# A change to a kernel

A Trainium2 kernel in raw Bass. Each change is traced through the code before it is run; then its result is given, and at the end why.

## The inputs

From the reference program:

~~~python
kernel_name = 'mk_vit_tower_d1_tok_img1024_r4_e7ac50'
~~~

The reference program's inputs, by name, type and shape:

~~~text
x: float32 [4, 1, 1024, 256]
L0_tok_W1: float32 [256, 128]
L0_tok_b1: float32 [128]
L0_tok_W2: float32 [128, 1]
L0_tok_b2: float32 [1]
L0_attn_ln1_g: float32 [256]
L0_attn_ln1_b: float32 [256]
L0_attn_ln2_g: float32 [256]
L0_attn_ln2_b: float32 [256]
L0_attn_att_mix_k: float32 [1, 1, 256]
L0_attn_att_mix_v: float32 [1, 1, 256]
L0_attn_att_mix_r: float32 [1, 1, 256]
L0_attn_time_decay: float32 [256]
L0_attn_time_first: float32 [256]
L0_attn_Wk: float32 [256, 256]
L0_attn_Wv: float32 [256, 256]
L0_attn_Wr: float32 [256, 256]
L0_attn_Wo: float32 [256, 256]
L0_attn_ffn_mix_k: float32 [1, 1, 256]
L0_attn_ffn_mix_r: float32 [1, 1, 256]
L0_attn_Wk_ffn: float32 [1024, 256]
L0_attn_Wr_ffn: float32 [256, 256]
L0_attn_Wv_ffn: float32 [256, 1024]
L0_ffn_Wg: float32 [256, 1]
L0_ffn_Wq: float32 [256, 256]
L0_ffn_Wk: float32 [256, 256]
L0_ffn_Wv: float32 [256, 256]
L0_ffn_Wo: float32 [256, 256]
~~~

## The kernel

This version passes the check below. Parts that the changes do not touch are left out, as marked.

~~~python
from contextlib import ExitStack
import numpy as np
import concourse.bass as bass
from concourse import mybir
F32 = mybir.dt.float32
F32R = mybir.dt.float32r
U32 = mybir.dt.uint32
ALU = mybir.AluOpType
ACT = mybir.ActivationFunctionType
AX = mybir.AxisListType
P = 128
B, T, C = 4, 1024, 256
NT = T // P
CH = C // P
TQ = 512
NQ = T // TQ
FFN = 1024
NF = FFN // P
H, DH = 16, 16
CAP = T // 2
KT = CAP // P
NG = 4
EPS = 1e-5
# ... lines 24 to 33 stand in the diff
    def times(self, per, k=0):
        fixed = self.plus * per + k
        return fixed if self.register is None else self.register * per + fixed
def every_batch(first_norm, iteration, eng):
    first_norm(Lap(0))
    iteration(Lap(0), None, Lap(1))
    with eng.Fori(0, B - 2) as i:
        iteration(Lap(1, i), Lap(0, i), Lap(2, i))
    iteration(Lap(B - 1), Lap(B - 2), None)
    iteration(None, Lap(B - 1), None)
def vit_tower(nc, x, vectors, tok_w1, tok_b1, tok_w2, tok_b2, w_k, w_v, w_r, w_o,
              w_kf, w_rf, w_vf, gate_w, w_q2, w_k2, w_v2, w_o2, identity, lower, out):
    nc.disable_value_cache = True
    ctx = ExitStack()
    with ctx:
        def sb(name, shape, dt=F32):
            return ctx.enter_context(nc.sbuf_tensor(name, shape, dt))
        per_batch = {}
        def sem(name, per):
            s = ctx.enter_context(nc.semaphore(name))
            per_batch[name] = per
            return (s, per)
        def upto(b, signal, k):
            return b.times(signal[1], k)
        W1 = sb("W1", [P, CH, P])
        W2 = sb("W2", [P, 1])
        B1 = sb("B1", [P, 1])
        B2 = sb("B2", [P, 1])
        WK = sb("WK", [P, CH, C])
        WV = sb("WV", [P, CH, C])
        WR = sb("WR", [P, CH, C])
        WO = sb("WO", [P, CH, C])
        WKF = sb("WKF", [P, CH, FFN])
        WRF = sb("WRF", [P, CH, C])
        WVF = sb("WVF", [P, NF, C])
        WG = sb("WG", [P, C])
        WQ2 = sb("WQ2", [P, CH, C])
        WK2 = sb("WK2", [P, CH, C])
        WV2 = sb("WV2", [P, CH, C])
        WO2 = sb("WO2", [P, NG, C])
        VEC = sb("VEC", [P, len(VECTORS), CH])
        IDN = sb("IDN", [P, P])
        LOW = sb("LOW", [P, P])
        def vec(name, c):
            i = VECTORS.index(name)
            return VEC[:, i, c:c + 1]
        with nc.sbuf_tensor("FIRST_STACKS", [P, H // 2, CAP], F32), nc.sbuf_tensor("XIN", [P, NT, C], F32) as XIN, \
                nc.sbuf_tensor("MA", [P, CH, T], F32) as MA:
            pass
        KS = sb("KS", [P, H, CAP], F32R)
        HX = sb("HX", [P, NT, C])
        XA = sb("XA", [P, NT, C])
        XN = sb("XN", [P, CH, T + 1])
        MB = sb("MB", [P, CH, T])
        KB = sb("KB", [P, CH, T])
        VR = sb("VR", [P, 2, CH, T])
        PP = sb("PP", [P, T + 1])
        EB = sb("EB", [P, CH, T])
# ... lines 92 to 132 left out
        HID = VR[:, :, :, :].rearrange("p a c t -> p (a c t)").rearrange("p (f t) -> p f t", t=TQ)
        KBT = KB[:, :, :].rearrange("p a t -> p (a t)").rearrange("p (t c) -> p t c", c=C)
        VT = VR[:, 0, :, :].rearrange("p a t -> p (a t)").rearrange("p (t c) -> p t c", c=C)
        E1, E2 = MB[:, 0, :], MB[:, 1, :]
        XT = XN[:, :, 1:T + 1]
        HT = MB[:, 0, :]
# ... lines 139 to 169 left out
        s_k = sem("k_out", 4)
        s_v = sem("v_out", 4)
# ... lines 172 to 191 left out
        s_mk = sem("mixed_k", 2)
        s_mv = sem("mixed_v", 2)
        s_mr = sem("mixed_r", 2)
# ... lines 195 to 253 left out
        emptied = ([(s_xnT, i + 1) for i in range(4)] + [(s_k, i + 1) for i in range(4)]
                   + [(s_v, i + 1) for i in range(4)] + [(s_r, i + 1) for i in range(4)]
# ... lines 256 to 261 left out
        pairs = {"kept": (s_at, 1), "q": (s_ql, 1), "k": (s_ql, 2),
# ... lines 263 to 279 left out
        LOADS = [(WK, w_k), (WV, w_v), (WR, w_r), (WO, w_o), (WKF, w_kf), (WRF, w_rf), (WVF, w_vf),
# ... lines 281 to 283 left out
        def restack(queue, eng, b, i, stored, stack, planes, carry=lambda cell: None):
# ... lines 285 to 359 left out
        def _(eng):
            def hold(cell):
                pool.tensor_tensor(HOLD[:, cell:cell + 1], HALF[:, 0:1], HALF[:, 0:1], ALU.mult)
            def power(b, dst, src, n, need, k, done):
                eng.wait_ge(need[0], upto(b, need, k))
# ... lines 365 to 414 left out
        def _(eng):
# ... lines 416 to 432 left out
            def to_channels(b, bank, src, need):
                for c in range(CH):
                    for q in range(NQ):
                        dst = bank()
                        for i in range(4):
                            t = 4 * q + i
                            if need is not None:
                                eng.wait_ge(need[0], upto(b, need, t + 1))
                            m = pe.transpose(dst[:, P * i:P * i + P], src(t, c), IDN[:, :])
                        filled(m)
            def pooling_filled(last_instruction):
                last_instruction.then_inc(s_pp2[0], 1)
            def turn_x(n, a):
                eng.wait_ge(s_x[0], upto(n, s_x, 16))
                for c in range(CH):
                    if a:
                        who, k = emptied2[c - 2]
                        eng.wait_ge(who[0], upto(a, who, k))
                    elif n.plus:
                        who = (s_hT, s_en)[c]
                        eng.wait_ge(who[0], upto(n, who, 1 - who[1]))
                    for t in range(NT):
                        m = pe.transpose(PC[:, c, t // 4, P * (t % 4):P * (t % 4) + P],
                                         XIN[:, t, P * c:P * c + P], IDN[:, :])
                    pooling_filled(m)
            def tanh_layer(n):
                eng.wait_ge(s_xT[0], upto(n, s_xT, 2))
                for q in range(NQ):
                    for c in range(CH):
                        m = pe.matmul(PC[:, 0, q, :], W1[:, c, :], XT[:, c, TQ * q:TQ * q + TQ],
                                      start=c == 0, stop=c == CH - 1)
                pooling_filled(m)
            def energies(n):
                eng.wait_ge(s_hT[0], upto(n, s_hT, 1))
                for t in range(NT):
                    m = pe.matmul(PC[:, 1, 0, t:t + 1], HT[:, P * t:P * t + P], W2[:, :], start=True, stop=True)
                pooling_filled(m)
            def gate_rows(b, a, n):
                eng.wait_ge(s_g[0], upto(b, s_g, 2))
                for q in range(2):
                    if n:
                        who = (s_hT, s_en)[q]
                        eng.wait_ge(who[0], upto(n, who, 1))
                    else:
                        who, k = emptied2[q - 2]
                        eng.wait_ge(who[0], upto(a, who, k))
                    for i in range(4):
                        t = 4 * q + i
                        m = pe.transpose(PC[:, q, 0, P * i:P * i + P], GC[:, t:t + 1].broadcast_to([P, P]), IDN[:, :])
                    m.then_inc(s_gf[0], 1)
            def norm(b):
                use, bank = ring(b, NORM_FROM)
                to_channels(b, bank, lambda t, c: VT[:, t, P * c:P * c + P], s_xn)
            def project(b, i):
                use, bank = ring(b, KVR_FROM + i)
                w, src, need = ((WK, MA, s_mk), (WV, MB, s_mv), (WR, EB, s_mr))[i // 4]
                d, q = divmod(i % 4, NQ)
                dst = bank()
                for c in range(CH):
                    eng.wait_ge(need[0], upto(b, need, c + 1))
                    m = pe.matmul(dst, w[:, c, P * d:P * d + P], src[:, c, TQ * q:TQ * q + TQ],
                                  start=c == 0, stop=c == CH - 1)
                filled(m)
            def output(b, a):
                use, bank = ring(b, MLP_FROM)
                assert MLP_FROM % 3 == KVR_FROM % 3
                for i in range(4):
                    dst = bank(a if i < 3 else None)
                    for j in range(2):
                        t = 2 * i + j
                        for d in range(CH):
                            eng.wait_ge(s_rw[0], upto(b, s_rw, d + 1))
                            m = pe.matmul(dst[:, C * j:C * j + C], KB[:, d, P * t:P * t + P], WO[:, d, :],
                                          start=d == 0, stop=d == CH - 1)
                    filled(m)
            def norm2(b):
                use, bank = ring(b, MLP_FROM + 4)
                to_channels(b, bank, lambda t, c: VT[:, t, P * c:P * c + P], s_xn2)
            def ffn_gate(b, q):
                use, bank = ring(b, FFN_FROM + 12 * q)
                for i in range(2):
                    dst = bank()
                    for j in range(2):
                        t = 4 * q + 2 * i + j
                        for c in range(CH):
                            eng.wait_ge(s_mr2[0], upto(b, s_mr2, c + 1))
                            m = pe.matmul(dst[:, C * j:C * j + C], MB[:, c, P * t:P * t + P], WRF[:, c, :],
                                          start=c == 0, stop=c == CH - 1)
                    filled(m)
            def hidden(b, q, blocks):
                use, bank = ring(b, FFN_FROM + 12 * q + 2 + blocks[0])
                for f in blocks:
                    dst = bank()
                    for c in range(CH):
                        eng.wait_ge(s_mk2[0], upto(b, s_mk2, c + 1))
                        m = pe.matmul(dst, WKF[:, c, P * f:P * f + P], MA[:, c, TQ * q:TQ * q + TQ],
                                      start=c == 0, stop=c == CH - 1)
                    filled(m)
            def hidden_products(b, q):
                use, bank = ring(b, FFN_FROM + 12 * q + 10)
                for i in range(2):
                    dst = bank()
                    for j in range(2):
                        for f in range(NF):
                            eng.wait_ge(s_hid[0], upto(b, s_hid, NF * q + f + 1))
                            t = 2 * i + j
                            m = pe.matmul(dst[:, C * j:C * j + C], HID[:, f, P * t:P * t + P], WVF[:, f, :],
                                          start=f == 0, stop=f == NF - 1)
                    filled(m)
            def pair(b, name):
# ... lines 543 to 548 left out
            def kept(b):
                dst = pair(b, "kept")
                eng.wait_ge(s_sel[0], upto(b, s_sel, 16))
                for c in range(CH):
                    for t in range(KT):
                        m = pe.transpose(dst[:, c, P * t:P * t + P], SEL[:, t, P * c:P * c + P], IDN[:, :])
                pair_filled(m)
                eng.wait_ge(s_at[0], upto(b, s_at, 1))
                for n, w in enumerate((WQ2, WK2)):
                    dst = pair(b, "qk"[n])
                    for d in range(CH):
                        for c in range(CH):
                            m = pe.matmul(dst[:, d, :], w[:, c, P * d:P * d + P], AT[:, c, :],
                                          start=c == 0, stop=c == CH - 1)
                    pair_filled(m)
                for n in range(2):
                    dst = pair(b, ("v", n))
                    for i in range(2):
                        t = 2 * n + i
                        for c in range(CH):
                            m = pe.matmul(dst[:, 0, C * i:C * i + C], AT[:, c, P * t:P * t + P],
                                          WV2[:, c, :], start=c == 0, stop=c == CH - 1)
                    pair_filled(m)
# ... lines 572 to 610 left out
                    dst = pair(b, ("exp", step, n))
                    j = 2 * g + n
                    for i in range(2):
                        m = pe.matmul(dst[:, i, :], KS[:, 2 * j + i, P * t:P * t + P], QS[:, j, :],
                                      start=True, stop=True)
                    pair_filled(m)
            def values(b, step):
                g, t = divmod(step, KT)
                if step == 0:
                    eng.wait_ge(s_vv[0], upto(b, s_vv, 2))
                eng.wait_ge(s_p[0], upto(b, s_p, 2 * step + 2))
                if t == 0:
                    eng.wait_ge(s_oT[0], upto(b, s_oT, g))
                for i in range(4):
                    probs = SLOTS[(2 * step + i // 2) % 4]
                    m = pe.matmul(PO[32 * i:32 * i + 32, :], VV[:, t, 4 * g + i, :], probs[:, i % 2, :],
                                  start=t == 0, stop=t == KT - 1, tile_position=(0, 32 * i))
                m.then_inc(s_pv[0], 1)
            def sums(b):
                for n in range(2):
                    dst = pair(b, ("sums", n))
                    for i in range(2):
                        g = 2 * n + i
                        eng.wait_ge(s_oT[0], upto(b, s_oT, g + 1))
                        for t in range(KT):
                            m = pe.transpose(dst[:, i, P * t:P * t + P], OT[:, g, P * t:P * t + P], IDN[:, :])
                    pair_filled(m)
            def inverse_sums(b):
                for n in range(2):
                    dst = pair(b, ("inverse", n))
                    eng.wait_ge(s_rw2[0], upto(b, s_rw2, n + 1))
                    for i in range(2):
                        for t in range(KT):
                            m = pe.transpose(dst[:, i, P * t:P * t + P],
                                             RWIDE[n][:, i, t, :], IDN[:, :])
                    pair_filled(m)
            def head_output(b):
                eng.wait_ge(s_on[0], upto(b, s_on, 2))
                for n in range(2):
                    dst = pair(b, ("out", n))
                    for i in range(2):
                        t = 2 * n + i
                        for g in range(NG):
                            m = pe.matmul(dst[:, 0, C * i:C * i + C], OT[:, g, P * t:P * t + P],
                                          WO2[:, g, :], start=g == 0, stop=g == NG - 1)
                    pair_filled(m)
            def first_norm(n):
                turn_x(n, None)
                tanh_layer(n)
                energies(n)
                norm(n)
                eng.wait_ge(s_w[0], ALL_LOADED)
                eng.wait_ge(s_room[0], 6)
            def iteration(b, a, n):
                if b:
                    for i in range(4):
                        project(b, i)
                if a:
                    kept(a)
                if b:
                    for i in range(4, 8):
                        project(b, i)
                for h in range(H // 2):
                    if a:
                        query_scores(a, h)
                    if b and h in R_BESIDE:
                        project(b, 8 + R_BESIDE.index(h))
                if a:
                    maxima_rows(a, b, 0)
                for step in range(NG * KT):
                    if a:
                        key_scores(a, step)
                        if step:
                            values(a, step - 1)
                        for h in BESIDE.get(step, ()):
                            later_query_scores(a, b, h)
                        if step == ROWS_STEP:
                            maxima_rows(a, b, 1)
                    if b and step == WO_STEP:
                        output(b, a)
                if a:
                    values(a, NG * KT - 1)
                    sums(a)
                if b:
                    norm2(b)
                if a:
                    inverse_sums(a)
                if b:
                    ffn_gate(b, 0)
                if a:
                    head_output(a)
                if b:
                    hidden(b, 0, range(NF))
                    hidden_products(b, 0)
                    ffn_gate(b, 1)
                if n:
                    turn_x(n, a)
                if b:
                    hidden(b, 1, range(4))
                if n:
                    tanh_layer(n)
                if b:
                    hidden(b, 1, range(4, NF))
                if n:
                    energies(n)
                if b:
                    hidden_products(b, 1)
                if b:
                    gate_rows(b, a, n)
                if n:
                    norm(n)
            eng.wait_ge(s_w0[0], FIRST_LOADED)
            eng.wait_ge(s_const[0], 3)
            every_batch(first_norm, iteration, eng)
        @block.scalar
        def _(eng):
# ... lines 727 to 761 left out
            def project_v(b):
                copy_banks(b, VR[:, 0, :, :], KVR_FROM + 4, s_v)
            def project_k(b):
                eng.wait_ge(s_scat[0], upto(b, s_scat, 0))
                copy_banks(b, KB, KVR_FROM, s_k)
            def project_r(b):
                copy_banks(b, VR[:, 1, :, :], KVR_FROM + 8, s_r)
            def r_exp(b, d):
# ... lines 770 to 773 left out
                act.activation(EE[:, :], VR[:, 1, d, :], ACT.Abs).then_inc(s_er[0], 1)
                eng.wait_ge(s_er[0], upto(b, s_er, 2 * d + 1))
                act.activation(EE[:, :], EE[:, :], ACT.Exp, scale=-1.0).then_inc(s_er[0], 1)
            def wkv_exp(b, d, i):
                buf, sign, step = ((E1, -1.0, 2), (E2, 1.0, 3), (EB[:, 0, :], 1.0, 4), (EB[:, 1, :], 1.0, 5))[i]
                eng.wait_ge(s_d[0], upto(b, s_d, 5 * d + step))
                act.activation(buf, buf, ACT.Exp, scale=sign).then_inc(s_ex[0], 1)
            def wkv_quotient(b, d, i):
                if i == 0:
                    eng.wait_ge(s_nd[0], upto(b, s_nd, 7 * d + 6))
                    act.activation(EB[:, 0, :], EB[:, 1, :], ACT.Ln).then_inc(s_y[0], 1)
                else:
                    eng.wait_ge(s_nd[0], upto(b, s_nd, 7 * d + 7))
                    act.activation(EB[:, 0, :], EB[:, 0, :], ACT.Exp).then_inc(s_y[0], 1)
# ... lines 788 to 794 left out
            def ffn_gate(b, q):
                use, bank = ring(b, FFN_FROM + 12 * q)
                LG = EB[:, :, :].rearrange("p c t -> p (c t)")[:, 2 * TQ * q:2 * TQ * q + 2 * TQ]
# ... lines 798 to 801 left out
            def log_gate(b, q):
                LG = EB[:, :, :].rearrange("p c t -> p (c t)")[:, 2 * TQ * q:2 * TQ * q + 2 * TQ]
# ... lines 804 to 827 left out
                    eng.wait_ge(s_gf[0], upto(b, s_gf, q + 1))
                    act.activation(GROWS[:, TQ * q:TQ * q + TQ], PC[:, q, 0, :], ACT.Copy).then_inc(s_grow[0], 1)
            def pair(b, name):
                u = pair_use[name]
                eng.wait_ge(s_pc[0], upto(b, s_pc, u + 1))
                return PC[:, u % 2, :, :]
            def kept(b):
                src = pair(b, "kept")
                act.activation(AT[:, :, :], src, ACT.Copy).then_inc(s_at[0], 1)
                for i in range(2):
                    src = pair(b, "qk"[i])
                    if i == 0:
                        eng.wait_ge(s_fin[0], upto(b, s_fin, 0))
                    act.activation(QHL[i][:, 0, :, :], src, ACT.Copy).then_inc(s_qh[0], 1)
                for n in range(2):
                    src = pair(b, ("v", n))
                    act.activation(VV[:, 2 * n:2 * n + 2, :, 0:DH],
                                   src[:, 0, :].rearrange("p (t h d) -> p t h d", t=2, d=DH), ACT.Copy)\
                       .then_inc(s_vv[0], 1)
            def maxima_rows(b, half):
                if half:
                    eng.wait_ge(s_pm[0], upto(b, s_pm, s_pm[1]))
                    src = PA[:, (MLP_FROM - 1) % 3, :]
                else:
                    src = pair(b, ("rows", 0))[:, 0, :]
                    eng.wait_ge(s_kw[0], upto(b, s_kw, 32))
                if half:
                    eng.wait_ge(s_mw[0], upto(b, s_mw, 16))
                act.activation(MHL[:, 0, :], src[0:8, :], ACT.Copy).then_inc(s_mh[0], 1)
            def exps(b, step):
                for n in range(2):
                    src = pair(b, ("exp", step, n))
                    if step > 1:
                        eng.wait_ge(s_pv[0], upto(b, s_pv, step - 1))
                    elif step == 0:
                        eng.wait_ge(s_qw[0], upto(b, s_qw, 32))
                    act.activation(SLOTS[(2 * step + n) % 4], src, ACT.Exp, scale=0.25).then_inc(s_p[0], 1)
                g, t = divmod(step, KT)
                if t == 0 and g > 0:
                    heads_out(b, g - 1)
            def attention_out(b):
                for n in range(2):
                    src = pair(b, ("out", n))
                    act.activation(SEL[:, 2 * n:2 * n + 2, :], src[:, 0, :].rearrange("p (t c) -> p t c", c=C),
                                   ACT.Copy).then_inc(s_o[0], 1)
            def heads_out(b, g):
                eng.wait_ge(s_pv[0], upto(b, s_pv, KT * (g + 1)))
                act.activation(OT[:, g, :], PO[:, :], ACT.Copy).then_inc(s_oT[0], 1)
            def first_norm(n):
                x_turned(n)
                tanh_layer(n)
                energies(n)
                norm(n)
            def iteration(b, a, n):
                if b:
                    project_k(b)
                if a:
                    kept(a)
                if b:
                    project_v(b)
                    act.preload_act_table_set("natural_log_exp_and_others")
                    wkv_exp(b, 0, 0)
                    wkv_exp(b, 0, 1)
                    project_r(b)
                if a:
                    maxima_rows(a, 0)
                if b:
                    r_exp(b, 0)
                    wkv_exp(b, 0, 2)
                    wkv_exp(b, 0, 3)
                for step in range(NG * KT):
                    if b:
                        if step == 1:
                            wkv_quotient(b, 0, 0)
                            r_exp(b, 1)
                        elif step == 2:
                            wkv_quotient(b, 0, 1)
                            wkv_exp(b, 1, 0)
                            wkv_exp(b, 1, 1)
                        elif step == 3:
                            wkv_exp(b, 1, 2)
                            wkv_exp(b, 1, 3)
                        elif step in (7, 8):
                            wkv_quotient(b, 1, step - 7)
                    if a:
                        exps(a, step)
                        if step == ROWS_STEP:
                            maxima_rows(a, 1)
                if a:
                    heads_out(a, NG - 1)
                if b:
                    norm2(b)
                    ffn_gate(b, 0)
                if a:
                    attention_out(a)
                if b:
                    log_gate(b, 0)
                    hidden(b, 0, range(NF))
                    ffn_gate(b, 1)
                    log_gate(b, 1)
                if n:
                    x_turned(n)
                if b:
                    hidden(b, 1, range(4))
                if n:
                    tanh_layer(n)
                if b:
                    hidden(b, 1, range(4, NF))
                if n:
                    energies(n)
                if b:
                    gate(b)
                if n:
# ... lines 941 to 945 left out
        def _(eng):
            def stats(b, src, need, per, st, mv, tiles=range(NT)):
                first, n = tiles[0], len(tiles)
                for t in tiles:
                    eng.wait_ge(need[0], upto(b, need, t // per + 1))
# ... lines 951 to 960 left out
                    use[0] += 1
                    eng.wait_ge(s_pa[0], upto(b, s_pa, u + 1))
                    return PA[:, u % 3, :]
                return use, bank
            def mixed(b, done, dst, name, c):
                dve.scalar_tensor_tensor(dst[:, c, :], EB[:, c, :], vec(name, c), XN[:, c, 0:T],
                                         ALU.mult, ALU.add).then_inc(done[0], 1)
            def pooling(b):
                eng.wait_ge(s_pp2[0], upto(b, s_pp2, 4))
                dve.tensor_scalar(EN[:, :, 0], PC[:, 1, 0, 0:NT], B2[:, :], None, ALU.add).then_inc(s_en[0], 1)
                eng.wait_ge(s_en[0], upto(b, s_en, 1))
                dve.tensor_reduce(ENM[:, :], EN[:, :, :], AX.X, ALU.max).then_inc(s_en[0], 1)
                eng.wait_ge(s_en[0], upto(b, s_en, 2))
                dve.tensor_tensor(END[:, :], EN[:, :, 0], ENM[:, :], ALU.subtract).then_inc(s_en[0], 1)
                eng.wait_ge(s_ee[0], upto(b, s_ee, 1))
                dve.tensor_reduce(ENS[:, :], ENE[:, :, :], AX.X, ALU.add).then_inc(s_pw[0], 1)
                eng.wait_ge(s_pw[0], upto(b, s_pw, 1))
                dve.reciprocal(ENR[:, :], ENS[:, :]).then_inc(s_pw[0], 1)
                eng.wait_ge(s_pw[0], upto(b, s_pw, 2))
                dve.tensor_tensor(PW[:, :], ENE[:, :, 0], ENR[:, :], ALU.mult).then_inc(s_pw[0], 1)
            def pool(b):
                eng.wait_ge(s_h2[0], upto(b, s_h2, 0))
                eng.wait_ge(s_pw[0], upto(b, s_pw, 3))
                eng.wait_ge(s_x[0], upto(b, s_x, 16))
                for t in range(NT):
                    dve.tensor_scalar(HX[:, t, :], XIN[:, t, :], PW[:, t:t + 1], None, ALU.mult).then_inc(s_h[0], 1)
            def pooled_stats(b):
                stats(b, HX, s_h, 1, s_st, MV)
                eng.wait_ge(s_st[0], upto(b, s_st, 2 * NT))
                dve.tensor_scalar(VE[:, 0:NT], MV[:, :, 1], EPS, None, ALU.add).then_inc(s_ve[0], 1)
                eng.wait_ge(s_ve[0], upto(b, s_ve, 1))
                dve.reciprocal(SCR[:, :], VE[:, 0:NT]).then_inc(s_ve[0], 1)
                eng.wait_ge(s_ve[0], upto(b, s_ve, 2))
                dve.tensor_tensor(VE[:, NT:2 * NT], MV[:, :, 1], SCR[:, :], ALU.mult).then_inc(s_ve[0], 1)
                eng.wait_ge(s_ve[0], upto(b, s_ve, 3))
                dve.tensor_scalar(VE[:, NT:2 * NT], VE[:, NT:2 * NT], EPS, None, ALU.add).then_inc(s_ve[0], 1)
            def norm(b):
                eng.wait_ge(s_rs[0], upto(b, s_rs, 1))
                dve.tensor_tensor(SCR[:, :], RS[:, 0:NT], RS[:, NT:2 * NT], ALU.mult).then_inc(s_sc[0], 1)
                eng.wait_ge(s_sc[0], upto(b, s_sc, 1))
                for t in range(NT):
                    dve.tensor_scalar(VT[:, t, :], HX[:, t, :], MV[:, t, 0:1], SCR[:, t:t + 1],
                                      ALU.subtract, ALU.mult).then_inc(s_xn[0], 1)
            def residual(b):
                for t in range(NT):
                    dve.tensor_scalar(XA[:, t, :], HX[:, t, :], MV[:, t, 0:1], RS[:, t:t + 1],
                                      ALU.subtract, ALU.mult).then_inc(s_xa[0], 1)
            def mix(b):
                for c in range(CH):
                    eng.wait_ge(s_xnT[0], upto(b, s_xnT, 2 * c + 2))
                    dve.tensor_tensor(EB[:, c, :], XN[:, c, 1:T + 1], XN[:, c, 0:T], ALU.subtract)\
                       .then_inc(s_dx[0], 1)
                for c in range(CH):
                    eng.wait_ge(s_dx[0], upto(b, s_dx, c + 1))
                    mixed(b, s_mk, MA, "mix_k", c)
            def mix_v(b):
                for c in range(CH):
                    mixed(b, s_mv, MB, "mix_v", c)
            def mix_r(b):
                for c in range(CH):
                    eng.wait_ge(s_mv[0], upto(b, s_mv, 2))
                    mixed(b, s_mr, EB, "mix_r", c)
            def wkv(b, d, steps):
                k, v, r = KB[:, d, :], VR[:, 0, d, :], VR[:, 1, d, :]
                before, now = PP[:, 0:T], PP[:, 1:T + 1]
                e1b, e2b = EB[:, 0, :], EB[:, 1, :]
                AA, BB = XN[:, 0, :], XN[:, 1, :]
                D, N = 5 * d, 7 * d
                if 0 in steps:
                    eng.wait_ge(s_k[0], upto(b, s_k, 4))
                    if d:
                        eng.wait_ge(s_d[0], upto(b, s_d, 5))
                    dve.tensor_tensor_scan(now, DECN[:, d:d + 1].broadcast_to([P, T]), k, NEG, ALU.add, ALU.max)\
                       .then_inc(s_pp[0], 1)
                if 1 in steps:
                    eng.wait_ge(s_pp[0], upto(b, s_pp, d + 1))
                    eng.wait_ge(s_v[0], upto(b, s_v, 4))
                    if d:
                        eng.wait_ge(s_nd[0], upto(b, s_nd, 5))
                    dve.scalar_tensor_tensor(E2, k, vec("first", d), before, ALU.add, ALU.subtract)\
                       .then_inc(s_d[0], 1)
                if 2 in steps:
                    eng.wait_ge(s_d[0], upto(b, s_d, D + 1))
                    dve.tensor_scalar(E1, E2, 0.0, None, ALU.max).then_inc(s_d[0], 1)
                if 3 in steps:
                    dve.tensor_scalar(E2, E2, 0.0, None, ALU.min).then_inc(s_d[0], 1)
                if 4 in steps:
                    eng.wait_ge(s_r[0], upto(b, s_r, 4))
                    eng.wait_ge(s_rw[0], upto(b, s_rw, d))
                    dve.scalar_tensor_tensor(e1b, before, DECN[:, d:d + 1], now, ALU.add, ALU.subtract)\
                       .then_inc(s_d[0], 1)
                if 5 in steps:
                    dve.tensor_tensor(e2b, k, now, ALU.subtract).then_inc(s_d[0], 1)
                if 6 in steps:
                    eng.wait_ge(s_er[0], upto(b, s_er, 2 * d + 1))
                    dve.tensor_scalar(r, r, 0.0, None, ALU.min).then_inc(s_rm[0], 1)
                if 7 in steps:
                    eng.wait_ge(s_ex[0], upto(b, s_ex, 4 * d + 4))
                    dve.tensor_tensor(V2[:, :], e2b, v, ALU.mult).then_inc(s_ev[0], 1)
                if 8 in steps:
                    dve.tensor_tensor_scan(BB[:, 1:T + 1], e1b, e2b, 0.0, ALU.mult, ALU.add).then_inc(s_ab[0], 1)
                if 9 in steps:
                    eng.wait_ge(s_ev[0], upto(b, s_ev, d + 1))
                    dve.tensor_tensor_scan(AA[:, 1:T + 1], e1b, V2[:, :], 0.0, ALU.mult, ALU.add)\
                       .then_inc(s_ab[0], 1)
                if 10 in steps:
                    eng.wait_ge(s_ex[0], upto(b, s_ex, 4 * d + 4))
                    eng.wait_ge(s_ab[0], upto(b, s_ab, 2 * d + 1))
                    dve.tensor_tensor(e2b, E1, BB[:, 0:T], ALU.mult).then_inc(s_nd[0], 1)
                if 11 in steps:
                    eng.wait_ge(s_ab[0], upto(b, s_ab, 2 * d + 2))
                    dve.tensor_tensor(V2[:, :], E1, AA[:, 0:T], ALU.mult).then_inc(s_nd[0], 1)
                if 12 in steps:
                    eng.wait_ge(s_nd[0], upto(b, s_nd, N + 1))
                    dve.tensor_tensor(e2b, e2b, E2, ALU.add).then_inc(s_nd[0], 1)
                if 13 in steps:
                    eng.wait_ge(s_nd[0], upto(b, s_nd, N + 2))
                    dve.tensor_tensor(E1, E2, v, ALU.mult).then_inc(s_nd[0], 1)
                if 14 in steps:
                    eng.wait_ge(s_nd[0], upto(b, s_nd, N + 4))
                    dve.tensor_tensor(V2[:, :], V2[:, :], E1, ALU.add).then_inc(s_nd[0], 1)
                if 15 in steps:
                    eng.wait_ge(s_er[0], upto(b, s_er, 2 * d + 2))
                    dve.scalar_tensor_tensor(e2b, EE[:, :], 1.0, e2b, ALU.add, ALU.mult).then_inc(s_nd[0], 1)
                if 16 in steps:
                    eng.wait_ge(s_y[0], upto(b, s_y, 2 * d + 1))
                    dve.tensor_tensor(e1b, r, e1b, ALU.subtract).then_inc(s_nd[0], 1)
                if 17 in steps:
                    eng.wait_ge(s_y[0], upto(b, s_y, 2 * d + 2))
                    dve.tensor_tensor(KB[:, d, :], V2[:, :], e1b, ALU.mult).then_inc(s_rw[0], 1)
            def norm2(b):
                use, bank = ring(b, MLP_FROM)
                for i in range(4):
                    src = bank()
                    pair = XA[:, 2 * i:2 * i + 2, :].rearrange("p t c -> p (t c)")
                    if i == 0:
                        eng.wait_ge(s_xa[0], upto(b, s_xa, NT))
                    dve.tensor_tensor(pair, pair, src, ALU.add).then_inc(s_x2[0], 1)
                stats(b, XA, s_x2, 2, s_st2, MV2)
                eng.wait_ge(s_st2[0], upto(b, s_st2, 2 * NT))
                dve.tensor_scalar(VE2[:, :], MV2[:, :, 1], EPS, None, ALU.add).then_inc(s_ve2[0], 1)
                eng.wait_ge(s_rs2[0], upto(b, s_rs2, 1))
                for t in range(NT):
                    dve.tensor_scalar(VT[:, t, :], XA[:, t, :], MV2[:, t, 0:1], RS2[:, t:t + 1],
                                      ALU.subtract, ALU.mult).then_inc(s_xn2[0], 1)
            def mix2(b):
                for c in range(CH):
                    eng.wait_ge(s_xn2T[0], upto(b, s_xn2T, 2 * c + 2))
                    dve.tensor_tensor(EB[:, c, :], XN[:, c, 1:T + 1], XN[:, c, 0:T], ALU.subtract)\
                       .then_inc(s_dx2[0], 1)
                for c in range(CH):
                    eng.wait_ge(s_dx2[0], upto(b, s_dx2, c + 1))
                    mixed(b, s_mr2, MB, "ffn_mix_r", c)
                for c in range(CH):
                    mixed(b, s_mk2, MA, "ffn_mix_k", c)
            def ffn_gate(b, q):
                LG = EB[:, :, :].rearrange("p c t -> p (c t)")[:, 2 * TQ * q:2 * TQ * q + 2 * TQ]
# ... lines 1118 to 1144 left out
            def router_logits(b, q):
# ... lines 1146 to 1150 left out
                for t in tiles:
# ... lines 1152 to 1154 left out
                    dve.tensor_tensor_reduce(out=EB[:, 0, 0:C], in0=KBT[:, t, :], in1=WG[:, :], scale=1.0, scalar=0.0,
# ... lines 1156 to 1164 left out
            def rank(b, half):
# ... lines 1166 to 1168 left out
                for t in tiles:
# ... lines 1170 to 1178 left out
                    dve.scalar_tensor_tensor(MA[:, 0, 0:P], rows[:, P * t:P * t + P], own, LOW[:, :],
# ... lines 1180 to 1194 left out
                dve.tensor_tensor(QHL[i][:, 1, :, :], src, QHL[i][:, 0, :, :].bitcast(F32), ALU.subtract)\
                   .then_inc(s_ql[0], 1)
            def maxima(b, h, n):
                src = pair(b, ("max", h, n))
                dve.tensor_reduce(NM[:, 2 * n:2 * n + 2, h], src, AX.X, ALU.max, negate=True)\
                   .then_inc(s_nm[0], 1)
            def later_maxima(b, h, t):
                u = 4 * (h - 8) + t
                eng.wait_ge(s_pm[0], upto(b, s_pm, u + 1))
                dve.tensor_reduce(NM[:, t, h:h + 1], PA[:, (MLP_FROM + u) % 3, :], AX.X, ALU.max, negate=True)\
                   .then_inc(s_nm[0], 1)
            def max_low(b, half):
                if half:
                    eng.wait_ge(s_pm[0], upto(b, s_pm, s_pm[1]))
                    src = PA[:, (MLP_FROM - 1) % 3, :]
                else:
                    src = pair(b, ("rows", 0))[:, 0, :]
                eng.wait_ge(s_mh[0], upto(b, s_mh, half + 1))
                dve.tensor_tensor(MHL[:, 1, :], src[0:8, :], MHL[:, 0, :].bitcast(F32), ALU.subtract)\
                   .then_inc(s_ml[0], 1)
            def inverse_sums(b):
                for n in range(2):
                    src = pair(b, ("sums", n))
                    sums = src.rearrange("p g (t i w) -> p g t i w", t=KT, i=4)[:, :, :, :, DH]
                    dve.reciprocal(RSUM[:, 2 * n:2 * n + 2, :, :].rearrange("p g t i -> p (g t) i"),
                                   sums.rearrange("p g t i -> p (g t) i")).then_inc(s_rsum[0], 1)
                for n in range(2):
                    eng.wait_ge(s_rsum[0], upto(b, s_rsum, n + 1))
                    dve.tensor_copy(RWIDE[n].rearrange("p g t (i w) -> p (g t i) w", w=32),
                                    RSUM[:, 2 * n:2 * n + 2, :, :].rearrange("p g t i -> p (g t i)")
                                    .unsqueeze(2).broadcast_to([P, 32, 32])).then_inc(s_rw2[0], 1)
            def normalise(b):
                for n in range(2):
                    src = pair(b, ("inverse", n))
                    dve.tensor_tensor(OT[:, 2 * n:2 * n + 2, :], OT[:, 2 * n:2 * n + 2, :], src, ALU.mult)\
                       .then_inc(s_on[0], 1)
            def finish(b):
                eng.wait_ge(s_gath[0], upto(b, s_gath, 16 * NT))
                for t in range(NT):
                    dve.scalar_tensor_tensor(H2[:, t, :], GA[:, t, :], G2[:, t:t + 1], H2[:, t, :],
                                             ALU.mult, ALU.add).then_inc(s_fin[0], 1)
            def first_norm(n):
                pooling(n)
                pool(n)
                pooled_stats(n)
                norm(n)
                mix(n)
                mix_v(n)
                mix_r(n)
                eng.wait_ge(s_w[0], ALL_LOADED)
                eng.wait_ge(s_room[0], 6)
            def iteration(b, a, n):
                if a:
                    if b:
                        eng.wait_ge(s_k[0], upto(b, s_k, 4))
                        eng.wait_ge(s_xz[0], upto(a, s_xz, 4))
                    clear(range(12, H), s_kz)
                    qk_low(a, 0)
                    eng.wait_ge(s_kz[0], upto(a, s_kz, 4))
                    qk_low(a, 1)
                if b:
                    residual(b)
                    wkv(b, 0, range(4))
                if a:
                    for h in range(H // 2):
                        for k in range(2):
                            maxima(a, h, k)
                    max_low(a, 0)
                if b:
                    wkv(b, 0, range(4, 13))
                beside = ((0, (13,)), (0, (14,)), (0, (15,)), (1, (0,)), (1, (1,)), (1, (2, 3)), (0, (16,)),
                          (0, (17,)), (1, (4,)), (1, (5,)), (1, (6,)), (1, (7,)), (1, (8,)), (1, (9,)), (1, (10,)),
                          (1, (11,)))
                for k in range(H):
                    if a:
                        for t in range(2):
                            later_maxima(a, H // 2 + k // 2, 2 * (k % 2) + t)
                    if b:
                        d, steps = beside[k]
                        wkv(b, d, steps)
                if b:
                    wkv(b, 1, (12,))
                if a:
                    max_low(a, 1)
                if b:
                    wkv(b, 1, range(13, 18))
                if b:
                    norm2(b)
                if a:
                    inverse_sums(a)
                if b:
                    mix2(b)
                if a:
                    normalise(a)
                if b:
                    ffn_gate(b, 0)
                if a:
                    finish(a)
                if b:
                    ffn(b, 0)
                    router(b, 0)
                    ffn_gate(b, 1)
                    router_logits(b, 0)
                if n:
                    pooling(n)
                if b:
                    ffn(b, 1)
                    router(b, 1)
                if n:
# ... lines 1304 to 1316 left out
                if n:
                    mix(n)
                    mix_v(n)
# ... lines 1320 to 1330 left out
def kernel(**inputs):
# ... lines 1332 to 1336 left out
    by_name = {
        "ln1_g": "L0_attn_ln1_g", "ln1_b": "L0_attn_ln1_b", "ln2_g": "L0_attn_ln2_g", "ln2_b": "L0_attn_ln2_b",
        "mix_k": "L0_attn_att_mix_k", "mix_v": "L0_attn_att_mix_v", "mix_r": "L0_attn_att_mix_r",
# ... lines 1340 to 1368 left out
~~~

## The check

Each version is built for the chip and then run in the instruction-level simulator with its race detector on. The run must end, and the outputs must be finite and agree with the reference within bounds. A version can fail by a data race, a semaphore race, a deadlock, NaN or inf, wrong values, a read of memory that it has not written, or a refusal by the build. The simulator fills memory that was never written with NaN and refuses most reads of bytes that still belong to an earlier tile. The race detector takes semaphore waits and drains, with what follows from them, as order. Queue order serves between TensorE's matmuls and transposes, except in the row-tile case below; on another engine it does not order a compute instruction's write after an earlier compute instruction's read, whatever the distance. It also counts as data races, when nothing orders them, two engines on one PSUM bank and 32-partition quadrant, reads included; two matmuls from different row tiles of one tiling mode into one bank and quadrant; and two Pool instructions in which different Q7 cores both read or both write the same 16 partitions, the cores being counted from each operand's start partition. A wait on an engine's compute instruction covers its earlier compute instructions. Most reads of SBUF or PSUM bytes last written under another tensor's name are refused, padding included.

## Change 1, to the kernel above

~~~diff
--- before.py
+++ after.py
@@ -24,10 +24,10 @@
 NEG = -1e38
 VECTORS = ["ln1_g", "ln1_b", "ln2_g", "ln2_b", "mix_k", "mix_v", "mix_r",
            "decay", "first", "ffn_mix_k", "ffn_mix_r"]
-BESIDE = {0: (8, 9), 1: (10, 11), 2: (12,), 3: (13,), 4: (14,), 5: (15,)}
+BESIDE = {0: (8,), 1: (9, 10), 2: (11,), 3: (12,), 4: (13,), 5: (14,), 6: (15,)}
 R_BESIDE = (0, 2, 4, 6)
-ROWS_STEP = 6
-WO_STEP = 10
+ROWS_STEP = 7
+WO_STEP = 13
 class Lap:
     def __init__(self, plus, register=None):
         self.plus, self.register = plus, register
~~~

### Trace

1. The diff has one hunk of constants.
   - `BESIDE`: heads 8..15, formerly over steps 0..5 (two, two, one, one, one, one), now run over steps 0..6 (one, two, one, one, one, one, one). It touches TensorE's `later_query_scores`, the PA banks and `s_pm`.
   - `ROWS_STEP` 6 to 7: the place of `maxima_rows(.., 1)` on TensorE and ScalarE; touches `MHL`, `s_mh` and `s_pm`.
   - `WO_STEP` 10 to 13: the place of `output(b, a)` on TensorE; touches the PA banks, `KB` and `s_rw`.

2. Head coverage. The new table lists 8; 9, 10; 11; 12; 13; 14; 15, which is eight heads in ascending order, each once. VectorE's loop reads `later_maxima(a, 8 + k // 2, 2*(k%2)+t)`, so u = 0..31 in the same order. PA bank `(MLP_FROM + u) % 3` therefore keeps its sequence. Head 15 is issued at step 6 and the rows at step 7, so the rows still follow all 32 score blocks.

3. TensorE's wait for the later maxima: can it starve? At trip k=14 VectorE runs wkv(1, step 10), which waits `s_ex >= 4*1+4 = 8`. ScalarE makes the eighth increment at its step 3, in `wkv_exp(b, 1, 3)`, ahead of `exps(a, 3)`. It has by then done exps 0..2, whose scores TensorE issues at steps 0..2. PA blocks issued up to step 2 are heads 8..11, u = 0..15, which feed VectorE trips k=0..7. VectorE gives wkv(1, 2) and (1, 3) at k=5, wkv(0, 16) at k=6, wkv(0, 17) at k=7 and wkv(1, 4), (1, 5) at k=8, k=9. `later_maxima` at k=8 and k=9 needs head 12, TensorE step 3.

4. Does that close a circle? ScalarE's step 3 waits `s_d >= 5+4` (k=8), so it needs head 12, issued by TensorE at step 3 after `key_scores(a, 3)` and `values(a, 2)`. `values(a, 2)` needs `s_p >= 2*2+2 = 6`, from exps(0..2), already done. The pair banks needed by `key_scores` at step 3 are emptied by earlier exps. `wkv_exp(b, 1, 3)` needs `s_d >= 10` (k=9), whose maxima are also head 12. No circle here.

5. ScalarE at step 7, with both a and b present. The loop body runs the `if b:` part first: `elif step in (7, 8): wkv_quotient(b, 1, step - 7)`. With d=1, i=0 it waits `s_nd >= 7*1+6 = 13` in the batch. Increments of `s_nd` per d: steps 10, 11, 12, 13, 14, 15, 16 give 1..7. The sixth for d=1 is wkv step 15.

6. Where does VectorE issue wkv(b, 1, 15)? After the k loop come `wkv(b, 1, (12,))`, then `max_low(a, 1)`, then `wkv(b, 1, range(13, 18))`. So `max_low(a, 1)` stands ahead of step 15. It contains `eng.wait_ge(s_mh[0], upto(b, s_mh, half + 1))`, a count of 2 for batch a.

7. Who makes that second `s_mh`? Only ScalarE's `maxima_rows`, once per half. The first is issued before the step loop. The second is under `if step == ROWS_STEP`, after `exps(a, step)`.
   - ROWS_STEP 6: exps(6), `maxima_rows(a, 1)`, then the step-7 wait for `s_nd`. VectorE had its `s_mh` already.
   - ROWS_STEP 7: the `s_nd` wait, then exps(7), then `maxima_rows(a, 1)`.

8. Could another increment open it? While ScalarE stands at `s_nd >= 13` for batch b, VectorE has given d=0's seven plus d=1's 10, 11, 12, so 10 for that batch. VectorE stands at `s_mh` = 2 for batch a, with 1 given. Each waits for what the other has queued behind its wait. ScalarE and VectorE are strict FIFO by the Trainium skill's PSUM page, and a sequencer wait is not passed. The printed lines show no other writer of either semaphore.

9. Is the path reached? Iteration one has a=None, so `max_low(a, 1)` is skipped and it passes. The first trip of `eng.Fori(0, B - 2)` has b = `Lap(1, i)`, a = `Lap(0, i)`; `Lap` defines no `__bool__`, so both are true, and i=0 meets the circle.

10. `WO_STEP` 13. `output` waits `s_rw >= 2`, from wkv(1, 17), itself behind `max_low(a, 1)`. At 10 or 13 it comes after TensorE's rows at 7. TensorE would in any case stall earlier for exps(7), which ScalarE never reaches. The bodies of the score helpers are left out and do not bear on the circle.

11. Weighing. The PA order and head coverage hold. The ScalarE–VectorE circle is met on every schedule, in the first iteration that overlaps two batches, and nothing printed points to an earlier fault. The forecast is a deadlock.

Verdict before the run: it deadlocks (chance of passing: 3 in 100).

### Result

The version deadlocked.

~~~text
DeadlockException: Deadlock detected!
simulate(): machine quiescent with 8 timeline(s) still parked — deadlock:
  Core 0: DVE waits for ACT, ACT waits for DVE.
  The program has branches, so an instruction said to be still to come may never run.
  Core 0: DVE is stuck at I-7378 (TensorTensor, kernel.py:1213): max_high (Sem186) is 1 and must be >= 2. ACT I-4972 (Activation, kernel.py:856) adds 1 on each pass of its loop, and ACT is stuck in that loop at I-5215; 5 more instructions would add to it.
  Core 0: ACT is stuck at I-5215 (Activation, kernel.py:784): num_den (Sem145) is 24 and must be >= 27. DVE I-7045 (TensorTensor, kernel.py:1069) adds 1 on each pass of its loop, and DVE is stuck in that loop at I-7378; 27 more instructions would add to it.
  Core 0: PE is stuck at I-8929 (FusedRegOps, just before kernel.py:614): max_in (Sem189) is 32 and must be >= 64. SP I-123 (DMACopy, kernel.py:336) adds 16 on each pass of its loop, and SP is stuck in that loop at I-130; 11 more instructions would add to it.
  Core 0: PL is stuck at I-334 (TensorTensor, kernel.py:365): norm2_var (Sem149) is 1 and must be >= 2. DVE I-7505 (TensorScalarPtr, kernel.py:1101) would add 1, but comes 47 instructions after I-7378, where DVE is stuck; 1 more instruction would add to it.
  Core 0: SP is stuck at I-130 (DMACopy, kernel.py:332): max_low (Sem187) is 1 and must be >= 2. DVE I-7003 (TensorTensor, kernel.py:1213) adds 1 on each pass of its loop, and D
~~~

## Trying a fix

Steps 5 to 8 of the trace name this circle. ACT's `num_den` is 24 of 27 (14 + 10 against 14 + 13) at line 784; DVE's `max_high` is 1 of 2 at line 1213. Moving d=1 quotients to steps 8 and 9 keeps all three new constants.

~~~diff
--- before.py
+++ after.py
@@ -908,6 +908,6 @@
                             wkv_exp(b, 1, 2)
                             wkv_exp(b, 1, 3)
-                        elif step in (7, 8):
-                            wkv_quotient(b, 1, step - 7)
+                        elif step in (8, 9):
+                            wkv_quotient(b, 1, step - 8)
                     if a:
                         exps(a, step)
~~~

ScalarE now runs `exps(a, 7)` and `maxima_rows(a, 1)` before it waits for `s_nd`, so VectorE can pass `max_low(a, 1)` and give wkv(1, 15). Both quotients still precede `output` at step 13, whose `s_rw` needs them. No count changes. The remaining risk is a hazard in left-out bank or helper lines brought by the later `WO_STEP` or the spread heads; the printed orders show no second circle. Chance of passing: 88 in 100.

The patched version passed the check.

The run confirms that the shifted quotients open the circle, with all three new constants kept and two batches overlapped; the patched version was not run on a chip. The patch cures the fault and adds no wait. It gives up placing the d=1 quotients ahead of `exps(a, 7)` and `exps(a, 8)`: each now comes one step later. Putting `maxima_rows(a, 1)` before the step-7 quotient is another place to mend; no run tested it.

## Why change 1 failed

The rule comes from the code's queue order: an increment that another engine needs before it can satisfy a wait must not be queued behind that wait. The Trainium skill's PSUM page calls the ScalarE and VectorE queues strict FIFO, so a chip would hang too (not run). Before the change, `ROWS_STEP = 6` protected these lines, because `maxima_rows(a, 1)` ran one step ahead of the first d=1 quotient.

The trace in hindsight. Steps 5 to 9 decided it; their counts of 13 and 10 within the batch are the message's 27 and 24 less batch 0's 14. The named iteration, b=1 with a=0, also agrees. Step 10 is false where it says TensorE "would in any case stall earlier for exps(7)": PE is stuck at `max_in` 32, needing 64, a wait in the left-out lines. SP's DMA adds to it, and SP is held by `max_low`. The failing run never reached `output` in that trip. The patched version did, and it passed with the new `BESIDE` and with `WO_STEP` at 13, so neither hid a second fault. That the circle has no other writer of `s_mh` rested on printed lines; the message names only the ScalarE activation.

To carry over. When a step constant moves one engine's increment within a loop, check which waits on that engine now come before it, and whether the awaited engine reaches their increments only after waiting for the moved one.
